# A change to a kernel

A Trainium2 kernel in raw Bass. Each change is traced through the code before it is run; then its result is given, and at the end why.

## The inputs

From the reference program:

~~~python
kernel_name = 'mk_prb_d2_jaxref_r8_e58cc0'
~~~

The reference program's inputs, by name, type and shape:

~~~text
L0_attn_x: float32 [1, 2048, 128]
L0_attn_Wkqv: float32 [16, 128, 264]
L0_attn_bkqv: float32 [16, 264]
L0_attn_Wp: float32 [128, 128]
L0_attn_bp: float32 [128]
L0_ffn_Wg: float32 [128, 8]
L0_ffn_We: float32 [8, 128, 128]
L1_attn_gamma: float32 [128]
L1_attn_beta: float32 [128]
L1_attn_W_in: float32 [512, 128]
L1_attn_b_in: float32 [512]
L1_attn_conv_w: float32 [256, 15]
L1_attn_conv_b: float32 [256]
L1_attn_W_x: float32 [40, 256]
L1_attn_W_dt: float32 [256, 8]
L1_attn_b_dt: float32 [256]
L1_attn_A_log: float32 [256, 16]
L1_attn_D_param: float32 [256]
L1_attn_W_out: float32 [128, 256]
L1_attn_b_out: float32 [128]
L1_ffn_Wqkv: float32 [6, 128, 3072]
L1_ffn_q_scale: float32 [6, 64]
L1_ffn_k_scale: float32 [6, 64]
L1_ffn_Wo: float32 [6, 1024, 128]
L1_ffn_ln_g: float32 [6, 128]
L1_ffn_ln_b: float32 [6, 128]
L1_ffn_W1: float32 [6, 128, 682]
L1_ffn_b1: float32 [6, 682]
L1_ffn_W2: float32 [6, 341, 128]
L1_ffn_b2: float32 [6, 128]
~~~

## The kernel

This version passes the check below. Parts that the changes do not touch are left out, as marked.

~~~python
from contextlib import ExitStack
import math
import numpy as np
import concourse.bass as bass
from concourse import mybir
F32 = mybir.dt.float32
BF16 = mybir.dt.bfloat16
ALU = mybir.AluOpType
ACT = mybir.ActivationFunctionType
X_AXIS = mybir.AxisListType.X
P = 128
T = 2048
NT = T // P
# ... lines 14 to 24 left out
L = 6
H = 16
DH = 64
INNER = H * DH
# ... lines 29 to 34 left out
NTILE = L * NT
# ... lines 36 to 45 left out
    def __init__(self, tensor, at=0):
        self.tensor, self.at = tensor, at
# ... lines 48 to 82 left out
def opening_sp(k):
    S, d, s = k.sy, k.d, k.sem
    S.dma_start(k.bqk[:], d["bqk"]).then_inc(s("keys"), 16)
    S.dma_start(k.wkT[:], d["wkT"]).then_inc(s("keys"), 16)
    for q in range(2):
        here = slice(NT // 2 * q, NT // 2 * (q + 1))
# ... lines 89 to 104 left out
def opening_pe(k):
    E, s, ps = k.te, k.sem, k.ps
    def key_bias(h):
        E.matmul(ps[:, 4, h:h + 1], k.wkT[:, h, 0:P], k.bqk[:, h, 0:1], start=True, stop=True, skip_group_check=True)
# ... lines 109 to 119 left out
    for b, heads in zip(HEAD_BANK, THREES):
        if b < 2:
            E.wait_ge(s("turned_out"), 3 + b)
        for i, h in enumerate(heads):
            mm = E.matmul(ps[:, b, i * (P + 1):(i + 1) * (P + 1)], k.wqT[:, h, :], k.wkT[:, h, :], start=True, stop=True, skip_group_check=True)
# ... lines 125 to 128 left out
    E.matmul(ps[:, 4, H0:2 * H0], k.ones0[:], k.bprod[:], start=True, stop=True, skip_group_check=True).then_inc(s("opening_mm"), 1)
# ... lines 130 to 132 left out
    for b, tiles in zip(TILE_BANK, THREES):
        for i, t in enumerate(tiles):
            mm = E.matmul(ps[:, b, i * NX:(i + 1) * NX], k.xnT[:, t * P:(t + 1) * P], k.wvg[:], start=True, stop=True, skip_group_check=True)
        mm.then_inc(s("opening_mm"), 1)
def opening_act(k):
    A, s, ps = k.ac, k.sem, k.ps
# ... lines 139 to 141 left out
    for q in range(NT // 4):
        A.wait_ge(s("turned"), q + 1)
        A.activation(k.xnT[:, q * 512:(q + 1) * 512], ps[:, q % 2, :], ACT.Copy).then_inc(s("turned_out"), 1)
    A.preload_act_table_set("natural_log_exp_and_others")
    for b, heads in zip(HEAD_BANK, THREES):
# ... lines 147 to 149 left out
        A.activation(k.G[:, h:h + n, :], of[:, :, 0:P], ACT.Copy, scale=P ** -0.5)
        A.activation(k.wvg[:, NV + NE + h:NV + NE + h + n], of[:, :, P], ACT.Copy, scale=P ** -0.5).then_inc(s("G"), 1)
    A.wait_ge(s("opening_mm"), 7)
    A.activation(k.bias[:], ps[:, 4, 0:2 * H0], ACT.Copy, scale=P ** -0.5).then_inc(s("G"), 1)
    A.wait_ge(s("kept"), 48)
    A.activation(k.alog[:], k.alog[:], ACT.Exp).then_inc(s("a_exp"), 1)
    for b, tiles in zip(TILE_BANK, THREES):
        n, t = len(tiles), tiles[0]
        A.wait_ge(s("val"), t // 3 + 1)
        A.activation(k.raw[:, t:t + n, :], ps[:, b, 0:n * NX].rearrange("p (t d) -> p t d", t=n)[:, :, NV:NX], ACT.Copy).then_inc(s("raw"), 1)
# ... lines 160 to 170 left out
    V, s, ps = k.ve, k.sem, k.ps
# ... lines 172 to 270 left out
class Events:
    def __init__(self, names):
        self.at = {name: i + 1 for i, name in enumerate(names)}
# ... lines 274 to 297 left out
    h, half, part = BATCH[b]
    return b, i, part * KB, KB if is_square(b) else (i + 1) * P
def group_of(b):
    h, half, part = BATCH[b]
# ... lines 302 to 306 left out
for U in range(NU):
    SLOTS.append(("piece", U, 0))
    if step_of(U) in VISITS:
        SLOTS.append(("visit", *VISITS[step_of(U)]))
SLOT_OF = {U: z for z, (what, U, i) in enumerate(SLOTS) if what == "piece"}
# ... lines 312 to 344 left out
    S, d, s = k.sy, k.d, k.sem
# ... lines 346 to 351 left out
    S, s = k.sy, k.sem
    at = u // NS * CH
# ... lines 354 to 357 left out
    A, s = k.ac, k.sem
# ... lines 359 to 380 left out
def unit_state(k, u):
    A, s = k.ac, k.sem
    A.wait_ge(s("scanned"), u + 1)
    A.activation(k.last[:, u % NS, :], k.hx[:, u % 2, :, CH - 1], ACT.Copy).then_inc(s("state"), 1)
# ... lines 385 to 392 left out
def fetch_tile(k, n):
    S, s, b, t, r = k.sy, k.sem, n % 2, n % NT, n % XRING
    S.dma_start(k.xc[:, r, 0:DH], k.xs[:, t + 1, 0:DH]).then_inc(s(f"xc{b}"), 16)
    S.dma_start(k.xc[1:P, r, DH:P], k.xs[0:P - 1, t + 1, DH:P]).then_inc(s(f"xc{b}"), 16)
    S.dma_start(k.xc[0:1, r, DH:P], k.xs[P - 1:P, t, DH:P]).then_inc(s(f"xc{b}"), 16)
def attention_sp(k):
    S, d, s = k.sy, k.d, k.sem
    at = {e: k.ev[e].at for e in k.ev}
    def save_values(heads, half):
        S.wait_ge(s("val"), 6 if half else 3)
        tiles = slice(NTH * half, NTH * (half + 1))
        S.dma_start(k.v_d[heads, half].rearrange("h c a n -> (c a) h n"), k.valL[:, heads, tiles, :].rearrange("p h t v -> p h (t v)")).then_inc(s("vd"), 16)
    def stage_values(b):
        h, half, part = BATCH[b]
# ... lines 407 to 410 left out
    save_values(slice(0, 2), 0)
# ... lines 412 to 414 left out
    save_values(slice(2, H0), 0)
# ... lines 416 to 418 left out
    for U in range(NU):
        b, i, j = *divmod(U, NTH), step_of(U)
        if i == 2 and b + 2 < NB:
            if b == 0:
                S.wait_ge(s("vd"), 32)
                save_values(slice(0, H0), 1)
# ... lines 425 to 443 left out
def attention_pe(k):
    E, s, ps = k.te, k.sem, k.ps
    gated = Count()
    at = {e: k.ev[e].at for e in k.ev}
# ... lines 448 to 458 left out
    def queries(group, c, to):
        t0 = group // H0 * TH + c * 512
        E.matmul(to, k.G[:, group % H0, :], k.xnT[:, t0:t0 + 512], start=True, stop=True, skip_group_check=True).then_inc(s("qp_mm"), 1)
    def experts(t, half, to):
        E.matmul(to, k.xnT[:, t * P:(t + 1) * P], k.we[:, half * 512:(half + 1) * 512], start=True, stop=True, skip_group_check=True).then_inc(s("expert_mm"), 1)
    def scores(U, z):
# ... lines 465 to 468 left out
        if masked is not None:
            o = (nk - P) % 512
            E.matmul(ps[:, r + masked, o:o + P], k.identb[:], k.causal[:], start=True, stop=False, skip_group_check=True)
        for o in range(0, nk, 512):
            w = min(512, nk - o)
            mm = E.matmul(ps[:, r + o // 512, 0:w], k.qp[:, group % 2, i * P:(i + 1) * P], k.xnT[:, k0 + o:k0 + o + w],
                          start=o // 512 != masked, stop=True, skip_group_check=True)
# ... lines 476 to 481 left out
    def visit(what, i, z):
        to = ps[:, 2 * (z % PAIRS):2 * (z % PAIRS) + 2, :]
# ... lines 484 to 487 left out
        elif what == "out":
            E.wait_ge(s("half_act"), at["act"]["sa0"])
            for t in range(NTH):
                mm = E.matmul(to[:, t // 4, t % 4 * P:(t % 4 + 1) * P], k.saT[:, t * P:(t + 1) * P], k.wp, start=True, stop=True, skip_group_check=True)
# ... lines 492 to 509 left out
        else:
            E.wait_ge(s("half_pool"), at["pool"][f"gate{2 * i + 1}"])
            for c in range(4):
                t0 = (4 * i + c) * P
                for a in range(ET):
                    mm = E.matmul(to[:, 0, c * P:(c + 1) * P], k.y0[:, a, t0:t0 + P], k.wout[:, a, :], start=a == 0, stop=a == ET - 1, skip_group_check=True)
# ... lines 516 to 522 left out
    def values(b, steps):
# ... lines 524 to 531 left out
        for f in steps:
# ... lines 533 to 538 left out
            mm = E.matmul(ps[WIN * c:WIN * (c + 1), value_bank(b), WIN * i0:WIN * NTH], k.vb[:, x, NTH * c + f // 4, :], of, start=f < 4, stop=f >= HALF - 4,
                          skip_group_check=True)
        if steps[-1] == HALF - 1:
            mm.then_inc(s("value_mm"), 1)
    def gather(b):
        E.wait_ge(s("ot"), b + 1)
        of = k.oT[:, b % 2, :].rearrange("p (i q v) -> p q i v", q=4, v=DV0)
        for q in range(4):
            mm = E.matmul(ps[WIN * q:WIN * (q + 1), value_bank(b), 256:256 + DV0 * NTH], k.pick[:], of[:, q, :, :], start=True, stop=True, skip_group_check=True)
# ... lines 548 to 560 left out
    for z, (what, U, i) in enumerate(SLOTS):
# ... lines 562 to 571 left out
def attention_dve(k):
    V, s, ps = k.ve, k.sem, k.ps
    ev = k.ev["dve"]
    at = {e: k.ev[e].at for e in k.ev}
# ... lines 576 to 644 left out
    for z, (what, U, i) in enumerate(SLOTS):
# ... lines 646 to 664 left out
def attention_act(k):
    A, s, ps = k.ac, k.sem, k.ps
    ev = k.ev["act"]
    at = {e: k.ev[e].at for e in k.ev}
    def exp(U, z):
        b, i, k0, nk = piece(U)
        r, (h, half, part) = 2 * (z % PAIRS), BATCH[b]
# ... lines 672 to 681 left out
    def experts(t, half, of):
# ... lines 683 to 685 left out
        A.activation(k.xe[:, 4 * half:4 * half + 4, :].rearrange("p e m -> p (e m)"), of, ACT.Copy).then_inc(s("xe"), 1)
    def gathered(b):
        to = k.oL1[:, b] if b < H0 else k.oL2[:, b - H0]
        A.wait_ge(s("pick_mm"), b + 1)
        A.activation(to.rearrange("p i v -> p (i v)"), ps[:, value_bank(b), 256:256 + DV0 * NTH], ACT.Copy).then_inc(s("oL"), 1)
    def visit(what, i, z):
        A.wait_ge(s("half_pe"), at["pe"][f"{what}{i}"])
        banks = ps[:, 2 * (z % PAIRS):2 * (z % PAIRS) + 2, :].rearrange("p a b -> p (a b)")
        if what == "sa":
            ins = A.activation(k.saT, banks, ACT.Copy)
        elif what == "out":
            ins = A.activation(k.sqr.rearrange("p t d -> p (t d)"), banks, ACT.Copy)
        elif what == "mo":
            ins = A.activation(k.mo_out[:, 4 * i:4 * i + 4, :].rearrange("p t d -> p (t d)"), banks[:, 0:512], ACT.Copy)
# ... lines 700 to 704 left out
        elif what == "xd":
            ins = A.activation(k.xd, banks[0:RX, :], ACT.Copy)
# ... lines 707 to 711 left out
        to = k.work[:, a, :]
# ... lines 713 to 723 left out
    def branch(j):
# ... lines 725 to 740 left out
        for n, (J, heads) in enumerate(COMBINE.items()):
# ... lines 742 to 744 left out
    for z, (what, U, i) in enumerate(SLOTS):
# ... lines 746 to 774 left out
def attention_pool(k):
    G, s = k.gp, k.sem
    ev = k.ev["pool"]
    at = {e: k.ev[e].at for e in k.ev}
# ... lines 779 to 786 left out
        for half in range(2):
# ... lines 788 to 826 left out
    def combine(n, h0, h1, done):
        here = slice(FIRST + 2 * NTH * h0, FIRST + 2 * NTH * h1)
        w, total = k.mneg[:, here], k.dsum[:, here]
        o = k.oL2[:, 2 * h0:2 * h1]
        both = o.rearrange("p b i v -> p (b i) v")
# ... lines 832 to 849 left out
    def branch(j):
# ... lines 851 to 885 left out
        for n, (J, (h0, h1)) in enumerate(COMBINE.items()):
# ... lines 887 to 925 left out
def heads_dve(k):
    V, s = k.ve, k.sem
    o = k.oL2.rearrange("p (h w) i v -> p h w i v", w=2)
    for q in range(2):
        to = slice(4 * q, 4 * q + 4)
        V.tensor_tensor(k.sa[:, to, :, :].rearrange("p g h v -> p h g v"), o[:, :, 0, to, :], bcast(k.rec0[:, :, to], 3, DV0), ALU.mult).then_inc(s("sa"), 1)
def residual_dve(k, acc_from):
    V, s, here = k.ve, k.sem, k.acc[:, NTH:NT, :]
    V.wait_ge(s("acc"), NT)
    for q in range(2):
        V.wait_ge(s("out_mm"), q + 1)
        V.tensor_tensor(here[:, 4 * q:4 * q + 4, :], here[:, 4 * q:4 * q + 4, :], acc_from[:, q, :].rearrange("p (t d) -> p t d", d=P), ALU.add).then_inc(s("out_sum"), 1)
def centre_dve(k):
    V, s = k.ve, k.sem
    here, xn, st = k.acc[:, NTH:NT, :], k.xn[:, NTH:NT, :], k.st[:, :, 0:NTH]
    V.wait_ge(s("out_sum"), 2)
    V.tensor_reduce(st[:, 0, :], here, X_AXIS, ALU.add).then_inc(s("v"), k.v.up())
    V.wait_ge(s("v"), k.v.n)
    V.tensor_scalar(st[:, 1, :], st[:, 0, :], -1.0 / P, None, ALU.mult).then_inc(s("v"), k.v.up())
    V.wait_ge(s("v"), k.v.n)
    V.tensor_tensor(xn, here, bcast(st[:, 1, :], 2, P), ALU.add).then_inc(s("ln_centred"), 1)
def variance_dve(k):
    V, s, st = k.ve, k.sem, k.st[:, :, 0:NTH]
    V.wait_ge(s("ln_squared"), 1)
    V.tensor_reduce(st[:, 2, :], k.sqr, X_AXIS, ALU.add).then_inc(s("v"), k.v.up())
    V.wait_ge(s("v"), k.v.n)
    V.tensor_scalar(st[:, 3, :], st[:, 2, :], 1.0 / P, EPS, ALU.mult, ALU.add).then_inc(s("v"), k.v.up())
    V.wait_ge(s("v"), k.v.n)
    V.reciprocal(st[:, 0, :], st[:, 3, :]).then_inc(s("v"), k.v.up())
    V.wait_ge(s("v"), k.v.n)
    V.tensor_scalar(st[:, 2, :], st[:, 0, :], -EPS, 1.0 + EPS, ALU.mult, ALU.add).then_inc(s("ln_var"), 1)
def normal_dve(k):
    V, s = k.ve, k.sem
    xn, st = k.xn[:, NTH:NT, :], k.st[:, :, 0:NTH]
    V.wait_ge(s("ln_std"), 3)
    V.tensor_tensor(xn, xn, bcast(st[:, 3, :], 2, P), ALU.mult).then_inc(s("ln_done"), 1)
    V.wait_ge(s("ln_done"), 1)
    V.tensor_tensor(k.hat, xn, bcast(st[:, 2, :], 2, P), ALU.mult).then_inc(s("hat"), 1)
def conv_dve(k, a, t):
    V, s = k.ve, k.sem
    x, y = k.mxp[a], k.mu[:, a, :]
    if t == 0:
        V.wait_ge(s("padded"), 1)
        V.wait_ge(s("in_out"), 2 * IN_ORDER.index(a) + 2)
        ins = V.tensor_scalar(y, x[:, 0:TH], k.taps[:, a, 0:1], k.cols[:, 6 + a:7 + a], ALU.mult, ALU.add)
    else:
        V.wait_ge(s("v"), k.conv_at)
        ins = V.scalar_tensor_tensor(y, x[:, t:t + TH], k.taps[:, a, t:t + 1], y, ALU.mult, ALU.add)
    if t < KC - 1:
        ins.then_inc(s("v"), k.v.up())
        k.conv_at = k.v.n
    else:
        ins.then_inc(s("conv"), 1)
LAST_STEP = NTILE + 7
LAST_FOUR = NTILE // 4 - 1
FIRST_UNIT = 23
CHUNK_STEPS = NS + 2
def unit_step(u):
    u -= UNITS // 2
    return FIRST_UNIT + u // NS * CHUNK_STEPS + u % NS
def units(n):
    return [u for u in range(UNITS // 2, UNITS) if unit_step(u) == n]
def chunk_first(c):
    return unit_step(c * NS)
def chunk_out(c):
    return unit_step(c * NS + NS - 1) + 2
LATER = range(NCH // 2, NCH)
CHUNK_LOAD = {chunk_first(c) - 3: c for c in LATER}
CHUNK_BEGIN = {chunk_first(c) - 2: c for c in LATER}
CHUNK_OUT = {chunk_out(c): c for c in LATER}
CHUNK_SAVE = {chunk_out(c) + 1: c for c in LATER}
CHUNK_LATE = {chunk_first(c) + 4: c for c in LATER}
def pair_table():
    table = {("side", -3): 3, ("side", -2): 2, ("q", 0): 0, ("k", 0): 1, ("turn_sa", 0): 2, ("out", 0): 0, ("side", -1): 3, ("q", 1): 1, ("k", 1): 2,
             ("rows_q", 0): 0, ("rows_k", 0): 3, ("scores", 0): 1}
    x, y, z, w = 0, 3, 2, 1
    for n in range(LAST_STEP):
        table.update({("q", n + 2): x, ("k", n + 2): y, ("side", n): z, ("rows_q", n + 1): x, ("rows_k", n + 1): y, ("late", n): z, ("extra", n): z,
                      ("scores", n + 1): x, ("mix0", n): w, ("mix1", n): y})
        if n == NTILE + 4:
            table["down_last", 0] = w
# ... lines 1007 to 1013 stand in the diff
    return (what[0], m) if 0 <= m < NTILE // 4 else (None, m)
def new_frame(n):
    return n % FRAME == 0 and n % NT != 0
def frames(n):
    return n // NT * (NT // FRAME - 1) + n % NT // FRAME
def halos(n):
    return n - n // NT
def load_projections(k, l):
# ... lines 1022 to 1028 stand in the diff
    return 1 if l == 0 else 1 + FRAME * (l - 1) + f + 1
def transformer_sp(k):
    S, d, s = k.sy, k.d, k.sem
    def load_layer(l):
        if l >= 2:
            S.wait_ge(s("k_mm"), NT * (l - 1))
        else:
            S.wait_ge(s("saved"), 16)
        load_projections(k, l)
        S.wait_ge(s("tab"), tables_up_to(l - 1, FRAME - 1))
        S.dma_start(k.qks[:].rearrange("p a b -> p (a b)"), d["qks"][l].partition_broadcast(P)).then_inc(s("qks"), 16)
    def load_forward(l):
        b = l % 2
        if l >= 2:
            S.wait_ge(s("down_mm"), NT // 4 * (l - 1))
        S.dma_start(k.w1[:, b, :], d["lw1"][l]).then_inc(s(f"wf{b}"), 16)
        for j, (o, w) in enumerate(FCH):
            S.dma_start(k.w2[0:w, b, j, :], d["lw2"][l, o:o + w, :]).then_inc(s(f"wf{b}"), 16)
        S.dma_start(k.colA[:, b, :], d["cols1"][l]).then_inc(s(f"wf{b}"), 16)
        S.dma_start(k.w2[FI - 256:FI - 255, b, 2, :], d["lb2"][l].unsqueeze(0)).then_inc(s(f"wf{b}"), 16)
    def next_tile(n):
        t = n % NT
        if n >= XRING:
            S.wait_ge(s("mixed"), 2 * (n - XRING + 2))
        if n >= NT:
            S.wait_ge(s("layer_x"), NT // 4 * (n // NT - 1) + t // 4 + 1)
        elif n >= NTH:
            S.wait_ge(s("copied"), 1)
        fetch_tile(k, n)
    def fetch_four(m, a, b):
        t = 4 * m % NT
        S.wait_ge(s("ys"), 4 * m + b)
        if m:
            S.wait_ge(s("xf_turned"), m)
        S.dma_start(k.xf[:, a:b, 0:DH], k.ys[:, t + 1 + a:t + 1 + b, 0:DH]).then_inc(s("xf"), 16)
        S.dma_start(k.xf[1:P, a:b, DH:P], k.ys[0:P - 1, t + 1 + a:t + 1 + b, DH:P]).then_inc(s("xf"), 16)
        S.dma_start(k.xf[0:1, a:b, DH:P], k.ys[P - 1:P, t + a:t + b, DH:P]).then_inc(s("xf"), 16)
    def keys_before(n):
        b = n % PRING
        S.wait_ge(s(f"xc{n % 2}"), 48 * (n // 2 + 1))
        if n >= PRING:
            S.wait_ge(s("mixed"), 2 * (n - PRING + 1))
        if n:
            S.dma_start(k.xp[0:WIN, b, :], k.xc[P - WIN:P, (n - 1) % XRING, :]).then_inc(s(f"xp{n % PRING}"), 16)
        S.dma_start(k.xp[WIN:P, b, :], k.xc[0:P - WIN, n % XRING, :]).then_inc(s(f"xp{n % PRING}"), 16)
    def load_chunk(c):
        at = slice((c - NCH // 2) * CH, (c - NCH // 2 + 1) * CH)
        S.wait_ge(s("decay"), NS * c)
        S.wait_ge(s("du_b"), NS * c)
        S.dma_start(k.dl(c), k.delta_d[:, :, at]).then_inc(s("chunk"), 16)
        S.dma_start(k.du(c), k.mu_d[:, :, at]).then_inc(s("chunk"), 16)
    def load_late(c):
        i = c - NCH // 2
        if i:
            S.wait_ge(s("mo_mm"), i)
            S.wait_ge(s("mo_saved"), 16 * i)
        S.dma_start(k.yg[:], k.mz_d[:, :, i * CH:(i + 1) * CH]).then_inc(s("late"), 16)
        S.dma_start(k.mo[:], k.acc_d[:, 2 * c:2 * c + 2, :]).then_inc(s("late"), 16)
    def save_chunk(c):
        i = c - NCH // 2
        S.wait_ge(s("mo"), i + 1)
        S.dma_start(k.sum_d[:, 2 * i:2 * i + 2, :], k.mo[:]).then_inc(s("mo_saved"), 16)
    def save_gates():
        S.wait_ge(s("in_out"), 4 * ET)
        S.dma_start(k.mz_d, k.mz).then_inc(s("saved"), 16)
    def save_sum():
        S.wait_ge(s("rest_sum"), 1)
        S.dma_start(k.acc_d, k.acc[:]).then_inc(s("bc_saved"), 16)
    def save_convolved():
        S.wait_ge(s("mu"), ET)
        S.dma_start(k.mu_d, k.mu).then_inc(s("saved"), 16)
    def save_factors():
        S.wait_ge(s("xd_out"), 2)
        S.dma_start(k.bc_d[:, TH:T], k.xd[R:RX, :]).then_inc(s("bc_saved"), 16)
    def save_rates():
# ... lines 1104 to 1111 left out
    for n in range(NTILE + 1):
# ... lines 1113 to 1122 left out
        if n % NT == (6 if n < NT else 2) and n // NT + 1 < L:
            load_layer(n // NT + 1)
        if n % NT == 8 and n // NT + 1 < L:
            load_forward(n // NT + 1)
        if n + 2 < NTILE:
            keys_before(n + 2)
        if n + 4 < NTILE:
            next_tile(n + 4)
        if n == NTILE - 1:
            fetch_four(LAST_FOUR, 0, 3)
        elif n == NTILE:
            fetch_four(LAST_FOUR, 3, 4)
        elif n % 4 == 0 and n:
            fetch_four(n // 4 - 1, 0, 4)
        if n == 4:
            load_forward(0)
        if n == 5:
            save_sum()
            save_gates()
        if n == max(SILU_STEPS):
            save_convolved()
        if n == FACTOR_STEP + 1:
            save_factors()
        if n == max(RATE_STEPS) + 1:
            save_rates()
            S.wait_ge(s("bc_saved"), 64)
            S.wait_ge(s("saved"), 32)
    S.wait_ge(s("mo_saved"), 16 * NCH // 2)
    S.wait_ge(s("k_mm"), NT * (L - 1))
    S.dma_start(k.accf[:, 0:NT // 2, :], k.acc_d[:, 0:NT // 2, :]).then_inc(s("acc_back"), 16)
    S.dma_start(k.accf[:, NT // 2:NT, :], k.sum_d).then_inc(s("acc_back"), 16)
def transformer_pe(k):
    E, s, ps = k.te, k.sem, k.ps
    held = {}
    def pair(key, *until):
        p = k.pair[key]
        for name, value in held.get(p, ()):
            E.wait_ge(s(name), value)
        held[p] = until
        return ps[:, 2 * p:2 * p + 2, :]
    def project(what, n, *until):
        l = n // NT
        at = ("q", "k").index(what) * INNER
        to = pair((what, n), *until)
        E.wait_ge(s("xcT"), n + 1)
        E.wait_ge(s(f"wqk{l % 2}"), 16 * (l // 2 + 1))
        for c in range(2):
            mm = E.matmul(to[:, c, :], k.xcT[:, n % 4, :], k.wqk[l % 2][:, at + 512 * c:at + 512 * (c + 1)], start=True, stop=True)
        mm.then_inc(s(what + "_mm"), 1)
    def turn_rows(what, n):
        to = pair(("rows_" + what, n), *((what + "T", n + 1),) if what == "q" or (n + 1) % FRAME == 0 else (("halo", halos(n + 1)),))
        E.wait_ge(s("normal_" + what), n + 1)
        w = 0 if what == "q" else 1
        for j in range(8):
            mm = E.transpose(to[:, j // 4, j % 4 * P:(j % 4 + 1) * P], k.rot[:, n % 2, w, 0, j * P:(j + 1) * P], k.ident[:])
        mm.then_inc(s(f"rows_{what}"), 1)
    def score_half(n, half, to):
        for j in range(4 * half, 4 * half + 4):
            for w in range(4):
                for o in range(2):
                    mm = E.matmul(to[WIN * w:WIN * (w + 1), o, j * DH:(j + 1) * DH], k.qT[o * DH:(o + 1) * DH, j, WIN * w:WIN * (w + 1)],
                                  k.kT[o * DH:(o + 1) * DH, n % 2, j, WIN * w:WIN * w + DH], start=False, stop=True, skip_group_check=True)
        return mm
    def scores_first(n):
        to = pair(("scores", n), ("weighed", n + 1))
        for w in range(4):
            for o in range(2):
                here, of = slice(o * DH, (o + 1) * DH), o * DH + (WIN if w else 0)
                E.matmul(to[WIN * w:WIN * (w + 1), o, :], k.identb[here, of:of + WIN], k.band[here, 0 if n % NT == 0 else 1, :], start=True, stop=False,
                         skip_group_check=True)
        E.wait_ge(s("qT"), n + 1)
        E.wait_ge(s("kT"), n + 1)
        if halos(n):
            E.wait_ge(s("halo"), halos(n))
        score_half(n, 0, to)
# ... lines 1198 to 1206 stand in the diff
                mm = E.matmul(to[:, o, j * P:(j + 1) * P], k.wvT[at, 4 * half + j, :], k.wo[at, 4 * half + j, :], start=True, stop=True, skip_group_check=True)
        mm.then_inc(s("fold_mm"), 1)
    def mix(n):
        to = [pair((f"mix{i}", n), ("mixT", 2 * n + i + 1)) for i in range(2)]
        E.wait_ge(s("prT"), n + 1)
        E.wait_ge(s(f"xp{n % PRING}"), 32 * (n // PRING + 1) - (0 if n % PRING else 16))
        prT = k.prT[:].rearrange("p (c a q) -> p c a q", a=2, q=WIN)
        for half in range(2):
            for w in range(4):
                at = slice(WIN * w, WIN * (w + 1))
                of = k.xc[at, n % XRING, :] if half == 0 else k.xp[at, n % PRING, :]
                mm = E.matmul(to[w // 2][:, w % 2, :], of, prT[at, :, 1 - half, :], start=half == 0, stop=half == 1, skip_group_check=True)
                if half == 1 and w % 2 == 1:
                    mm.then_inc(s("mixed"), 1)
    def side(n):
        until = []
        if n >= 1:
            until.append(("ys", n))
        if n + 3 < NTILE:
            until.append(("xcT", n + 4))
        if new_frame(n + 1) and n + 1 < NTILE:
# ... lines 1228 to 1233 stand in the diff
            E.transpose(to[:, 1, 0:P], k.xc[:, (n + 3) % XRING, :], k.ident[:]).then_inc(s("xc_turned"), 1)
        if new_frame(n + 1) and n + 1 < NTILE:
            E.wait_ge(s("kT"), n + 1)
            E.matmul(to[:, 1, P:3 * P], k.turn[:], k.kT[:, n % 2, :, P:KW], start=True, stop=True, skip_group_check=True).then_inc(s("halo_mm"), 1)
        if n in CHUNK_OUT:
            E.wait_ge(s("y_gated"), CHUNK_OUT[n] - NCH // 2 + 1)
            for t in range(2):
                for a in range(ET):
# ... lines 1242 to 1251 stand in the diff
    def turn_normal(m, to):
        E.wait_ge(s("xf_normal"), m + 1)
        for t in range(4):
            mm = E.transpose(to[:, 1, t * P:(t + 1) * P], k.xf[:, t, :], k.ident[:])
        mm.then_inc(s("xf_turned"), 1)
    def up(m, j, to):
        o, w = FCH[j]
        E.wait_ge(s("xfT"), m + 1)
        l = m // (NT // 4)
        E.wait_ge(s(f"wf{l % 2}"), 96 * (l // 2 + 1))
        E.matmul(to[0:w, 0, :], k.w1[:, l % 2, FI + o:FI + o + w], k.xfT[:], start=True, stop=True)
        E.matmul(to[0:w, 1, :], k.w1[:, l % 2, o:o + w], k.xfT[:], start=True, stop=True).then_inc(s("up_mm"), 1)
    def down(m, to):
        E.wait_ge(s("hv"), 3 * m + 3)
        for t in range(4):
            for j, w in enumerate(FROWS):
                mm = E.matmul(to[:, 0, t * P:(t + 1) * P], k.hv[0:w, j, t * P:(t + 1) * P], k.w2[0:w, m // (NT // 4) % 2, j, :], start=j == 0, stop=j == 2,
                              skip_group_check=True)
        mm.then_inc(s("down_mm"), 1)
    def down_last(j):
        w = FROWS[j]
        to = pair(("down_last", 0)) if j == 0 else ps[:, 2 * k.pair["down_last", 0]:2 * k.pair["down_last", 0] + 2, :]
        E.wait_ge(s("hv"), 3 * LAST_FOUR + j + 1)
        for t in range(4):
            mm = E.matmul(to[:, 0, t * P:(t + 1) * P], k.hv[0:w, j, t * P:(t + 1) * P], k.w2[0:w, (L - 1) % 2, j, :], start=j == 0 and t == 0, stop=j == 2,
                          skip_group_check=True)
        if j == 2:
            mm.then_inc(s("down_mm"), 1)
    def forward(n):
        what, m = forward_step(n)
        if n >= NTILE + 4:
            if what:
                j = int(what[2])
                up(m, j, pair(("extra", n), ("hv", 3 * m + j + 1)))
            down_last(n - NTILE - 4)
        elif n % 4 == 2:
            until = [("xfT", m + 1)] if what else []
            if m >= 1:
                until.append(("layer_x", m))
            to = pair(("extra", n), *until) if until else None
            if m >= 1:
                down(m - 1, to)
            if what:
                turn_normal(m, to)
        elif what:
            j = int(what[2])
            up(m, j, pair(("extra", n), ("hv", 3 * m + j + 1)))
    def project_q(n):
        project("q", n, ("rotated_q", n + 1))
    def project_k(n):
        project("k", n, ("rotated_k", n + 1))
    def turn_heads():
        to = pair(("turn_sa", 0), ("turned_out", TURNED + 2))
        for q in range(2):
            E.wait_ge(s("sa"), q + 1)
            for c in range(4):
                mm = E.transpose(to[:, q, c * P:(c + 1) * P], k.sa[:, 4 * q + c, :, :].rearrange("p h v -> p (h v)"), k.ident[:])
            mm.then_inc(s("turned"), 1)
    def output():
        to = pair(("out", 0), ("out_sum", 2))
        for q in range(2):
            E.wait_ge(s("turned_out"), TURNED + q + 1)
            for c in range(4):
                t = 4 * q + c
                mm = E.matmul(to[:, q, c * P:(c + 1) * P], k.saT[:, t * P:(t + 1) * P], k.wp, start=True, stop=True, skip_group_check=True)
            mm.then_inc(s("out_mm"), 1)
    def turn_hat():
        to = pair(("extra", HAT_STEP), ("turned_out", TURNED + 4))
        E.wait_ge(s("hat"), 1)
        for q in range(2):
            for c in range(4):
                mm = E.transpose(to[:, q, c * P:(c + 1) * P], k.hat[:, 4 * q + c, :], k.ident[:])
            mm.then_inc(s("turned"), 1)
    def project_in(place, n, m):
        to = pair((place, n), ("in_out", 2 * IN_ORDER.index(m) + 2))
# ... lines 1327 to 1329 left out
    def factors(n):
        to = pair(("late", n), ("xd_out", 2))
# ... lines 1332 to 1334 left out
                mm = E.matmul(to[0:RX, q, :], k.wx[:, a, :], k.mu[:, a, q * 512:(q + 1) * 512], start=a == 0, stop=a == ET - 1)
            mm.then_inc(s("xd_mm"), 1)
    def rates(n, a):
        to = pair(("late", n), ("dt_out", a + 1))
        E.wait_ge(s("xd_out"), 2)
        for q in range(2):
            mm = E.matmul(to[:, q, :], k.wdt[:, a * P:(a + 1) * P], k.xd[0:R, q * 512:(q + 1) * 512], start=True, stop=True)
        mm.then_inc(s("dt_mm"), 1)
    side(-3)
    side(-2)
    project_q(0)
    project_k(0)
    turn_heads()
    output()
    project_q(1)
    project_k(1)
    side(-1)
    E.wait_ge(s("fixed"), 32)
    E.wait_ge(s("band"), 1)
    turn_rows("q", 0)
    turn_rows("k", 0)
    scores_first(0)
    scores_second(0)
    for n in range(LAST_STEP):
        if n + 2 < NTILE:
            project_q(n + 2)
            project_k(n + 2)
        if n <= NTILE:
            side(n)
        if n + 1 < NTILE:
            turn_rows("q", n + 1)
            turn_rows("k", n + 1)
        if n in IN_LATE:
            E.wait_ge(s("small"), 80)
            project_in("late", n, IN_LATE[n])
        if n == FACTOR_STEP:
            factors(n)
        if n in RATE_STEPS:
            rates(n, RATE_STEPS[n])
        for place, l, half in FOLDS.get(n, ()):
            fold(place, n, l, half)
        forward(n)
        if n == HAT_STEP:
            turn_hat()
        if n in IN_EXTRA:
            project_in("extra", n, IN_EXTRA[n])
        if n + 1 < NTILE:
            scores_first(n + 1)
        if n < NTILE:
            mix(n)
        if n + 1 < NTILE:
            scores_second(n + 1)
def transformer_act(k):
    A, s, ps = k.ac, k.sem, k.ps
    def pair(*key):
        p = k.pair[key]
        return ps[:, 2 * p:2 * p + 2, :]
    def flat(*key):
        return pair(*key).rearrange("p a b -> p (a b)")
    def lengths(n):
        A.wait_ge(s("squares"), n + 1)
        A.activation(k.lnx[:], k.sx[:, n % 2, :], ACT.Ln, scale=65536.0).then_inc(s("lnx"), 1)
        A.wait_ge(s("lnx"), n + 1)
        if n >= 2:
            A.wait_ge(s("normal_k"), n - 1)
        A.activation(k.rn[:, n % 2, :], k.lnx[:], ACT.Exp, scale=-0.5, bias=k.ln256[:]).then_inc(s("rn"), 1)
    def square(what, n):
        w = 0 if what == "q" else 1
        A.wait_ge(s(what + "_mm"), n + 1)
        if n:
            A.wait_ge(s("summed"), n)
        A.activation(k.sq[:, w, :], flat(what, n), ACT.Square).then_inc(s("sq_" + what), 1)
    def turned_input(n):
        A.wait_ge(s("xc_turned"), n + 1)
        if n >= 4:
            A.wait_ge(s("k_mm"), n - 3)
# ... lines 1411 to 1420 stand in the diff
        A.wait_ge(s("rows_q"), n + 1)
        if n:
            A.wait_ge(s("lscore"), n)
        A.activation(k.qT.rearrange("p j n -> p (j n)"), flat("rows_q", n), ACT.Copy).then_inc(s("qT"), 1)
    def keys_out(n):
        b = n % 2
        of = flat("rows_k", n).rearrange("p (j n) -> p j n", n=P)
        A.wait_ge(s("rows_k"), n + 1)
        if n >= 2:
            A.wait_ge(s("lscore"), n - 1)
        A.activation(k.kT[:, b, :, WIN:KW], of, ACT.Copy).then_inc(s("kT"), 1)
        if (n + 1) % FRAME:
            A.activation(k.kT[:, 1 - b, :, 0:WIN], of[:, :, P - WIN:P], ACT.Copy).then_inc(s("halo"), 1)
    def halo_turned(n):
        A.wait_ge(s("halo_mm"), frames(n))
        A.activation(k.kT[:, n % 2, :, 0:WIN], pair("side", n - 1)[:, 1, P:3 * P].rearrange("p (j n) -> p j n", n=WIN), ACT.Copy).then_inc(s("halo"), 1)
    def probs(n, o):
        of = pair("scores", n)[:, o, :]
        A.wait_ge(s("top_s"), n + 1)
        for j in range(8):
            here = of[:, j * DH:(j + 1) * DH]
            ins = A.activation(here, here, ACT.Exp, bias=k.nmxl[:, n % 2, 8 * o + j:8 * o + j + 1])
        ins.then_inc(s("exp"), 1)
    def mix_out(n, i):
        A.wait_ge(s("mixed"), 2 * n + i + 1)
        if n:
            A.wait_ge(s("fin_mm"), n)
        A.activation(k.mixT[:, :, 2 * i:2 * i + 2, :].rearrange("p c w q -> p w c q"), pair(f"mix{i}", n).rearrange("p w (c q) -> p w c q", q=WIN), ACT.Copy).then_inc(s("mixT"), 1)
    def normal_turned(m):
        A.wait_ge(s("xf_turned"), m + 1)
        if m:
            A.wait_ge(s("up_mm"), 3 * m)
        l = m // (NT // 4)
        A.wait_ge(s(f"wf{l % 2}"), 96 * (l // 2 + 1))
        A.activation(k.xfT[:], pair("extra", 4 * m + 6)[:, 1, :], ACT.Identity, bias=k.colA[:, l % 2, 1:2], scale=k.colA[:, l % 2, 0:1]).then_inc(s("xfT"), 1)
    def gelu(m, j):
        o, w = FCH[j]
        A.wait_ge(s("up_mm"), 3 * m + j + 1)
        if m:
            A.wait_ge(s("down_mm"), m)
        A.activation(k.hv[0:w, j, :], pair("extra", 4 * m + 7 + j)[0:w, 0, :], ACT.Gelu, bias=k.colA[0:w, m // (NT // 4) % 2, 2 + j:3 + j]).then_inc(s("gelu"), 1)
    def turned_heads(q):
        A.wait_ge(s("turned"), TURNED + q + 1)
        A.activation(k.saT[:, q * 512:(q + 1) * 512], pair("turn_sa", 0)[:, q, :], ACT.Copy).then_inc(s("turned_out"), 1)
    def norm_squared():
        A.wait_ge(s("ln_centred"), 1)
        A.activation(k.sqr, k.xn[:, NTH:NT, :], ACT.Square).then_inc(s("ln_squared"), 1)
    def turned_hat(q):
        A.wait_ge(s("turned"), TURNED + 3 + q)
        A.activation(k.mxT[:, q * 512:(q + 1) * 512], pair("extra", HAT_STEP)[:, q, :], ACT.Identity, bias=k.cols[:, 1:2], scale=k.cols[:, 0:1]).then_inc(s("turned_out"), 1)
    def projected_in(place, n, m):
        for q in range(2):
            of = pair(place, n)[:, q, :]
            A.wait_ge(s("in_mm"), 2 * IN_ORDER.index(m) + q + 1)
            if m < ET:
                A.activation(k.mxp[m][:, PAD + q * 512:PAD + (q + 1) * 512], of, ACT.Identity, bias=k.cols[:, 2 + m:3 + m]).then_inc(s("in_out"), 1)
            else:
                A.activation(k.mz[:, m - ET, q * 512:(q + 1) * 512], of, ACT.Silu, bias=k.cols[:, 2 + m:3 + m]).then_inc(s("in_out"), 1)
    def convolved(a):
        A.wait_ge(s("conv"), a + 1)
        A.activation(k.mu[:, a, :], k.mu[:, a, :], ACT.Silu).then_inc(s("mu"), 1)
    def factors(n):
        for q in range(2):
            A.wait_ge(s("xd_mm"), q + 1)
            A.activation(k.xd[:, q * 512:(q + 1) * 512], pair("late", n)[0:RX, q, :], ACT.Copy).then_inc(s("xd_out"), 1)
    def rates(n, a):
        A.wait_ge(s("saved"), 32)
        A.wait_ge(s("dt_mm"), a + 1)
        A.activation(k.delta[:, a, :], flat("late", n), ACT.Identity, bias=k.cols[:, 8 + a:9 + a]).then_inc(s("dt_out"), 1)
    def softplus(a):
        A.wait_ge(s("dt_out"), a + 1)
        if a:
            A.wait_ge(s("delta"), a)
        to = k.dec[:, 0:TH]
        A.activation(to, k.delta[:, a, :], ACT.Abs).then_inc(s("dt_abs"), 1)
        A.wait_ge(s("dt_abs"), a + 1)
        A.activation(to, to, ACT.Exp, scale=-1.0).then_inc(s("a"), k.a.up())
        A.wait_ge(s("a"), k.a.n)
        A.activation(to, to, ACT.Ln, bias=1.0).then_inc(s("log1p"), 1)
    turned_input(0)
    turned_input(1)
    square("q", 0)
    square("k", 0)
    A.wait_ge(s("prepared"), 1)
    turned_heads(0)
    turned_heads(1)
    lengths(0)
    square("q", 1)
    square("k", 1)
    turned_input(2)
    queries_out(0)
    keys_out(0)
    lengths(1)
    for n in range(LAST_STEP):
        if 1 <= n <= NTILE:
            mix_out(n - 1, 0)
            mix_out(n - 1, 1)
        if n + 2 < NTILE:
            square("q", n + 2)
            square("k", n + 2)
        if n < NTILE:
            probs(n, 0)
            probs(n, 1)
        if n == 0:
# ... lines 1525 to 1530 stand in the diff
        if new_frame(n + 1) and n + 1 < NTILE:
            halo_turned(n + 1)
        if n + 1 < NTILE:
            queries_out(n + 1)
            keys_out(n + 1)
        for u in units(n + 1):
            A.wait_ge(s("chunk"), 32 * (u // NS - NCH // 2 + 1))
            unit_decay(k, u)
        if n in IN_LATE:
            projected_in("late", n, IN_LATE[n])
        if n == FACTOR_STEP:
            factors(n)
        if n in RATE_STEPS:
            rates(n, RATE_STEPS[n])
        for place, l, half in FOLDS.get(n, ()):
            folded(place, n, l, half)
        what, m = forward_step(n)
        if what == "turn_normal":
            normal_turned(m)
        elif what:
            if n < NTILE:
                A.preload_act_table_set("gelu_and_others")
            gelu(m, int(what[2]))
        if n == HAT_STEP:
            turned_hat(0)
            turned_hat(1)
        if n in IN_EXTRA:
            projected_in("extra", n, IN_EXTRA[n])
        if n in SILU_STEPS:
            convolved(SILU_STEPS[n])
        if what and what != "turn_normal" and n < NTILE - 1 or IN_EXTRA.get(n, 0) >= ET:
            A.preload_act_table_set("natural_log_exp_and_others")
        if n + 2 < NTILE:
            lengths(n + 2)
        if n in RATE_STEPS:
            softplus(RATE_STEPS[n])
def transformer_dve(k):
    V, s, ps = k.ve, k.sem, k.ps
    def pair(*key):
        p = k.pair[key]
        return ps[:, 2 * p:2 * p + 2, :]
    def heads(*key):
        return pair(*key).rearrange("p a (h d) -> p (a h) d", d=DH)
    def top(n):
        V.wait_ge(s("lscore"), n + 1)
        V.tensor_reduce(k.nmxl[:, n % 2, :], heads("scores", n), X_AXIS, ALU.max, negate=True).then_inc(s("top_s"), 1)
    def weigh(n):
        V.wait_ge(s("exp"), 2 * n + 2)
        V.tensor_reduce(k.suml[:], heads("scores", n), X_AXIS, ALU.add).then_inc(s("v"), k.v.up())
        V.wait_ge(s("v"), k.v.n)
        V.reciprocal(k.recl[:], k.suml[:]).then_inc(s("v"), k.v.up())
        V.wait_ge(s("v"), k.v.n)
        V.tensor_tensor(k.pr[:].rearrange("p (h d) -> p h d", d=DH), heads("scores", n), bcast(k.recl[:], 2, DH), ALU.mult).then_inc(s("weighed"), 1)
        V.wait_ge(s("weighed"), n + 1)
        if n:
            V.wait_ge(s("mixed"), 2 * n)
        V.transpose(k.prT[:], k.pr[:]).then_inc(s("prT"), 1)
    def rotate(what, n):
        w = 0 if what == "q" else 1
        V.wait_ge(s("tab"), tables_up_to(n // NT, n % FRAME))
        V.wait_ge(s("sq_" + what), n + 1)
        if n >= 2:
            V.wait_ge(s("rows_" + what), n - 1)
        V.tensor_tensor(k.rot[:, n % 2, w, :, :].rearrange("p c (h d) -> p c h d", d=DH), bcast(heads(what, n), 1, 2),
                        bcast(k.tab[:, n % FRAME, 2 * w:2 * w + 2, :], 2, H), ALU.mult).then_inc(s("rotated_" + what), 1)
    def sum_squares(n):
        V.wait_ge(s("sq_q"), n + 1)
        V.wait_ge(s("sq_k"), n + 1)
        V.tensor_reduce(k.ss[:], k.sq.rearrange("p w (h d) -> p (w h) d", d=DH), X_AXIS, ALU.add).then_inc(s("summed"), 1)
        V.wait_ge(s("summed"), n + 1)
        if n >= 2:
            V.wait_ge(s("rn_better"), n - 1)
        V.tensor_scalar(k.sx[:, n % 2, :], k.ss[:], 1e-24, None, ALU.max).then_inc(s("squares"), 1)
    def finish(n):
        l, t = n // NT, n % NT
# ... lines 1606 to 1608 left out
        V.tensor_tensor(k.ys[:, t + 1, :], k.xs[:, t + 1, :], pair("side", n + 1)[:, 0, 0:P], ALU.add).then_inc(s("ys"), 1)
    def chunk_sum(c):
        i = c - NCH // 2
        V.wait_ge(s("late"), 32 * (i + 1))
        V.wait_ge(s("mo_mm"), i + 1)
        V.tensor_tensor(k.mo[:], k.mo[:], pair("side", chunk_out(c))[:, 0, P:3 * P].rearrange("p (t d) -> p t d", t=2), ALU.add).then_inc(s("mo"), 1)
# ... lines 1615 to 1671 left out
    for n in range(LAST_STEP):
# ... lines 1673 to 1694 left out
        if n == 1:
            normal_dve(k)
            V.wait_ge(s("turned"), TURNED + 2)
            V.memset(k.hv[DH:DH + WIN, 2, :], 1.0)
# ... lines 1699 to 1719 left out
def transformer_pool(k):
# ... lines 1721 to 1732 left out
    def gate(c):
        G.wait_ge(s("y_sum"), NS * (c + 1))
        G.wait_ge(s("late"), 32 * (c - NCH // 2 + 1))
        G.tensor_tensor(k.yg[:], k.yg[:], k.ym(c), ALU.mult).then_inc(s("y_gated"), 1)
    def add(what, n):
        w, (a, b) = 0 if what == "q" else 1, (k.rot[:, n % 2, 0 if what == "q" else 1, c, :].rearrange("p (h d) -> p h d", d=DH) for c in range(2))
        G.wait_ge(s("rotated_" + what), n + 1)
        G.tensor_tensor(a[:, :, 0:DH // 2], a[:, :, 0:DH // 2], b[:, :, DH // 2:DH], ALU.add)
        G.tensor_tensor(a[:, :, DH // 2:DH], a[:, :, DH // 2:DH], b[:, :, 0:DH // 2], ALU.add).then_inc(s("added_" + what), 1)
# ... lines 1742 to 1751 left out
    def normal(what, n):
        w = 0 if what == "q" else 1
        of = k.rot[:, n % 2, w, 0, :].rearrange("p (h d) -> p h d", d=DH)
        G.wait_ge(s("rn_better"), n + 1)
        G.wait_ge(s("added_" + what), n + 1)
        G.tensor_tensor(of, of, bcast(k.rn[:, n % 2, H * w:H * (w + 1)], 2, DH), ALU.mult).then_inc(s("normal_" + what), 1)
# ... lines 1758 to 1788 left out
    tables(0, slice(0, FRAME))
# ... lines 1790 to 1802 left out
    for n in range(LAST_STEP):
# ... lines 1804 to 1835 left out
        if f < FRAME and 1 <= l < L:
            tables(l, slice(f, f + 1))
def transformer_out(k, out):
    S, s = k.sy, k.sem
# ... lines 1840 to 1843 left out
def build(nc, d, out):
    k = Kernel(nc, d, out)
    with ExitStack() as ctx:
        def sb(name, shape, dt=F32, c=ctx):
            return c.enter_context(nc.sbuf_tensor(name, shape, dt))
        k.ps = ctx.enter_context(nc.psum_tensor("ps", [P, 8, 512], F32))
# ... lines 1850 to 1853 left out
        k.last, k.tail, k.half = sb("last", [P, NS, ET]), sb("tail", [P, ET, PAD]), sb("half", [P, 1])
# ... lines 1855 to 1862 left out
        k.rotary, k.qks, k.turn = sb("rotary", [P, FRAME, 4, DH]), sb("qks", [P, 4, DH]), sb("turn", [P, P])
        k.wp, k.rec0 = sb("wp", [P, P])[:], sb("rec0", [P, H0, NTH])[:]
        k.v_d = nc.dram_tensor("values_scratch", [H0, 2, 4, WIN, NTH * DV0], F32).ap()
        with ExitStack() as c:
# ... lines 1867 to 1900 left out
            k.ev = {e: Events(names) for e, names in HALF_EVENTS.items()}
# ... lines 1902 to 1912 left out
        k.wqk.append(sb("wqk1", [P, 2 * INNER])[:])
        k.wvT, k.wo, k.wvo = sb("wvT", [P, 8, P]), sb("wo", [P, 8, P]), sb("wvo", [P, 2, H, P])
        with ExitStack() as c:
# ... lines 1916 to 1918 left out
            k.mxT = k.wvo[:, 1, 0:8, :].rearrange("p a b -> p (a b)")
# ... lines 1920 to 1938 left out
            k.tab, k.band = sb("tab", [P, FRAME, 4, DH], c=c), sb("band", [P, 2, 512], BF16, c=c)
# ... lines 1940 to 1958 left out
def constants():
# ... lines 1960 to 1963 left out
    half = np.arange(0, DH, 2, dtype=np.float64)
    freq = np.tile(1.0 / 10000.0 ** (half / DH), 2)
    base = np.tile((half + 0.4 * DH) / (1.4 * DH), 2)
    pos = np.arange(FRAME * P, dtype=np.float64)[:, None] - FRAME * P // 2
    scale = base[None, :] ** (pos / (WIN // 2))
    sign = np.where(np.arange(DH) < DH // 2, -1.0, 1.0)
    cos, sin = np.cos(pos * freq), np.sin(pos * freq) * sign
    swap = lambda x: np.concatenate([x[:, DH // 2:], x[:, :DH // 2]], 1)
    rotary = np.stack([8 * cos * scale, swap(8 * sin * scale), cos / scale, swap(sin / scale)], 1)
    c["rotary"] = rotary.reshape(FRAME, P, 4, DH).transpose(1, 0, 2, 3).astype(np.float32)
    phi = -FRAME * P * freq
    turn = np.zeros((2 * DH, 2 * DH))
    fac = base ** (FRAME * P / (WIN // 2))
    for h in range(2):
        for f in range(DH):
            o = h * DH
            turn[o + f, o + f] = np.cos(phi[f]) * fac[f]
            turn[o + (f + DH // 2) % DH, o + f] = sign[f] * np.sin(phi[f]) * fac[f]
# ... lines 1982 to 1984 left out
    i, j = q % WIN, np.arange(DH)[None, :]
    keep = (j <= i + WIN) & (j >= i)
    rows = [np.where(keep & ((j >= WIN) | (q % DH >= WIN)), 0.0, -1e30), np.where(keep, 0.0, -1e30)]
    c["band"] = np.stack([np.tile(x, (1, 8)) for x in rows], 1).astype(np.float32)
    return c
def kernel(**inputs):
    import concourse.bacc as bacc
    from concourse.bass_utils import run_bass_kernel_spmd
    a = {k: np.asarray(v) for k, v in inputs.items()}
    wkqv, bkqv = a["L0_attn_Wkqv"], a["L0_attn_bkqv"]
    host = constants()
    host.update({
# ... lines 1997 to 2003 left out
    host.update({
# ... lines 2005 to 2009 left out
    b1 = np.zeros((L, P, 6), np.float32)
    for j, (o, w) in enumerate(FCH):
        b1[:, :w, j] = a["L1_ffn_b1"][:, FI + o:FI + o + w]
        b1[:, :w, 3 + j] = a["L1_ffn_b1"][:, o:o + w]
    host.update({
# ... lines 2015 to 2020 left out
    for name, v in host.items():
# ... lines 2022 to 2027 left out
~~~

## The check

Each version is built for the chip and then run in the instruction-level simulator with its race detector on. The run must end, and the outputs must be finite and agree with the reference within bounds. A version can fail by a data race, a semaphore race, a deadlock, NaN or inf, wrong values, a read of memory that it has not written, or a refusal by the build. The simulator fills memory that was never written with NaN and refuses most reads of bytes that still belong to an earlier tile.

## Change 1, to the kernel above

~~~diff
--- before.py
+++ after.py
@@ -1007,7 +1007,9 @@
         x, y, z, w = z, w, y, x
     return table
 FOLDS = {0: (("late", 0, 0), ("extra", 0, 1))}
-FOLDS.update({NT * (l - 1) + 8 + half: (("late", l, half),) for l in range(1, L) for half in range(2)})
+FOLD_STEPS = {NT * (l - 1) + 8 + j: (l, j) for l in range(1, L) for j in range(8)}
+def folds_up_to(l):
+    return 2 + 8 * l
 def forward_step(n):
     what = (("up1", 8), ("up2", 9), ("turn_normal", 6), ("up0", 7))[n % 4]
     m = (n - what[1]) // 4
@@ -1022,7 +1024,7 @@
     S, d, s, b = k.sy, k.d, k.sem, l % 2
     if l:
         S.dma_start(k.wqk[b], d["lwqk"][l, :, :]).then_inc(s(f"wqk{b}"), 16)
-        S.wait_ge(s("fold_mm"), 2 * l)
+        S.wait_ge(s("fold_mm"), folds_up_to(l - 1))
     S.dma_start(k.wvT[:], d["lwvT"][l].rearrange("(j p) n -> p j n", p=P)).then_inc(s("wvo"), 16)
     S.dma_start(k.wo[:], d["lwo"][l].rearrange("(j p) n -> p j n", p=P)).then_inc(s("wvo"), 16)
 def tables_up_to(l, f):
@@ -1198,9 +1200,16 @@
     def scores_second(n):
         p = k.pair["scores", n]
         score_half(n, 1, ps[:, 2 * p:2 * p + 2, :]).then_inc(s("lscore"), 1)
+    def fold_two(n, to):
+        l, j = FOLD_STEPS[n]
+        E.wait_ge(s("wvo"), 32 * (l + 1))
+        for o in range(2):
+            at = slice(o * DH, (o + 1) * DH)
+            mm = E.matmul(to[:, o, 3 * P:4 * P], k.wvT[at, j, :], k.wo[at, j, :], start=True, stop=True, skip_group_check=True)
+        mm.then_inc(s("fold_mm"), 1)
     def fold(place, n, l, half):
-        to = pair((place, n), ("folded", 2 * l + half + 1))
-        E.wait_ge(s("wvo"), 32 * (l + 1))
+        to = pair((place, n), ("folded", half + 1))
+        E.wait_ge(s("wvo"), 32)
         for j in range(4):
             for o in range(2):
                 at = slice(o * DH, (o + 1) * DH)
@@ -1228,6 +1237,9 @@
             until.append(("halo", halos(n + 1)))
         if n in CHUNK_OUT:
             until.append(("mo", CHUNK_OUT[n] - NCH // 2 + 1))
+        if n in FOLD_STEPS:
+            l, j = FOLD_STEPS[n]
+            until.append(("folded", folds_up_to(l - 1) + j + 1))
         to = pair(("side", n), *until)
         if n + 3 < NTILE:
             E.wait_ge(s(f"xc{(n + 3) % 2}"), 48 * ((n + 3) // 2 + 1))
@@ -1242,10 +1254,12 @@
                     mm = E.matmul(to[:, 0, (1 + t) * P:(2 + t) * P], k.yg[:, a, t * P:(t + 1) * P], k.wout[:, a, :], start=a == 0, stop=a == ET - 1,
                                   skip_group_check=True)
             mm.then_inc(s("mo_mm"), 1)
+        if n in FOLD_STEPS:
+            fold_two(n, to)
         if n >= 1:
             l = (n - 1) // NT
             E.wait_ge(s("mixT"), 2 * n)
-            E.wait_ge(s("folded"), 2 * l + 2)
+            E.wait_ge(s("folded"), folds_up_to(l))
             for c in range(H):
                 mm = E.matmul(to[:, 0, 0:P], k.mixT[:, c, :, :].rearrange("p w q -> p (w q)"), k.wvo[:, l % 2, c, :], start=c == 0, stop=c == H - 1, skip_group_check=True)
             mm.then_inc(s("fin_mm"), 1)
@@ -1411,10 +1425,15 @@
         if new_frame(n - 2):
             A.wait_ge(s("halo_mm"), frames(n - 2))
         A.activation(k.xcT[:, n % 4, :], pair("side", n - 3)[:, 1, 0:P], ACT.Copy).then_inc(s("xcT"), 1)
-    def folded(place, n, l, half):
-        A.wait_ge(s("fold_mm"), 2 * l + half + 1)
+    def folded_two(n):
+        l, j = FOLD_STEPS[n]
+        A.wait_ge(s("fold_mm"), folds_up_to(l - 1) + j + 1)
         if l >= 2:
             A.wait_ge(s("fin_mm"), NT * (l - 1))
+        to = k.wvo[:, l % 2, :, :].rearrange("p (o j) n -> p o j n", o=2)[:, :, j, :]
+        A.activation(to, pair("side", n)[:, :, 3 * P:4 * P], ACT.Copy).then_inc(s("folded"), 1)
+    def folded(place, n, l, half):
+        A.wait_ge(s("fold_mm"), half + 1)
         to = k.wvo[:, l % 2, :, :].rearrange("p (o j) n -> p o j n", o=2)[:, :, 4 * half:4 * half + 4, :]
         A.activation(to, pair(place, n).rearrange("p o (j n) -> p o j n", n=P), ACT.Copy).then_inc(s("folded"), 1)
     def queries_out(n):
@@ -1525,6 +1544,8 @@
             norm_squared()
         if n + 3 < NTILE:
             turned_input(n + 3)
+        if n in FOLD_STEPS:
+            folded_two(n)
         for u in units(n):
             if u // NS + 1 < NCH:
                 unit_state(k, u)
~~~

### Trace

1. The diff in order.
 - `FOLD_STEPS` replaces the two-step folds of layers 1 to 5 with eight steps each. `folds_up_to(l)` is 2 + 8l.
 - `load_projections` waits `fold_mm` at `folds_up_to(l - 1)` before reloading wvT and wo.
 - PE gains `fold_two`, writing `to[:, o, 3 * P:4 * P]` of a side pair for o = 0, 1. `fold` now serves layer 0 only.
 - `side` adds `("folded", ...)` to its pair's release list, calls `fold_two`, and changes the `folded` wait before the final product.
 - ACT gains `folded_two`, reading columns 384 to 511 of both side banks into wvo. `folded` becomes layer 0 only.
 - The ACT loop calls `folded_two(n)` after `turned_input(n + 3)`.

2. Do the counts agree? Layer 0 gives two increments at step 0. For l=1 the steps are 8 to 15, and `folds_up_to(0) + j + 1` gives 3 to 10. For l=2 the steps are 24 to 31, giving 11 to 18. For l=5 they are 72 to 79, giving 35 to 42. Folds are issued in step order and each adds one, so the targets are exact. At n=17 the final product has l=1 and waits `folded` at 10, whose last increment belongs to step 15. The counts close.

3. Can the load or the pair rotation deadlock? `load_layer(1)` is at SP step 6 and waits `fold_mm` 2, met at step 0; `fold_two` at step 8 waits `wvo` 64. `load_layer(2)` is at step 18 and waits `fold_mm` 10, met at PE step 15. For l=2, `folded_two` waits `fin_mm` 16, and at step 24 the PE has already issued those products. The release `folded` of step n is produced by ACT in its own iteration n, behind waits on earlier PE work and the fold itself. The printed waits form no cycle.

4. Are the columns and operands legal? Bank 0 of the side pair holds 0:128 (final product) and 128:384 (chunk output); bank 1 holds 0:128 (transpose) and 128:384 (halo). Columns 384:512 are unused in both, so no bytes overlap. Each fold is [128, 128] fp32 within one bank, with K=64 rows at 0 or 64, and the two row tiles go to different banks. `start=True` clears written bits over the whole bank, as the Trainium skill's PSUM page states, but each group in these banks is complete before the next begins on PE, so no partial sum is lost.

5. Does wvo get the right slots? `rearrange("p (o j) n -> p o j n", o=2)[:, :, j, :]` takes slots o*8+j, matching the old half slices. Layer 1 writes `wvo[:, 1]`, which `mxT` aliases until its readers finish. The lines fixing IN_EXTRA are left out, and the old fold also began at step 8, so nothing is concluded there.

6. Byte overlap is not the only question: is a bank touched by two engines at once? The Trainium skill's PSUM page says that any two engines on one bank × quadrant at the same time collide, disjoint columns included, and that the hardware does not arbitrate. Thus each new access needs ordering per bank.

7. Bank 1, PE against ACT, at n=8. PE in `side(8)` issues `E.transpose(to[:, 1, 0:P], k.xc[:, (n + 3) % XRING, :], ...).then_inc(s("xc_turned"), 1)`, raising `xc_turned` to 12. With no wait on ACT's read, it goes on to `fold_two(8, to)`, which waits only `wvo` 64, long met, and writes bank 1, columns 384:512, for o=1. ACT runs `turned_input(11)`: it waits `xc_turned` 12 and `k_mm` 8, then copies `pair("side", n - 3)[:, 1, 0:P]`, which is bank 1 of `pair("side", 8)`, all 128 partitions. Does an earlier ACT wait lie beyond the fold? In iteration 8 ACT has waited `mixed` 16, `q_mm` and `k_mm` 11, and `top_s` 9. The projections precede `side(8)`, and `top_s` 9 needs only `lscore` 9 from PE step 7. None covers the fold.

8. Does the conditional wait in `turned_input` cover it? It reads `if new_frame(n - 2): A.wait_ge(s("halo_mm"), frames(n - 2))`. For `turned_input(n + 3)` that is new_frame(n+1), the case where PE writes the halo product into bank 1 after the transpose. That wait protects exactly this kind of access, but it names `halo_mm`, which is raised before `fold_two`, and no `fold_mm` wait was added. `folded_two(n)` waits `fold_mm` only after `turned_input` has been issued. The pair of accesses is unordered.

9. Bank 0, PE against ACT, at n=8. After `fold_two`, PE waits `mixT` 16 and `folded` at `folds_up_to(0)` = 2, then writes sixteen matmuls into `to[:, 0, 0:P]`. ACT's `folded_two(8)` waits `fold_mm` 3 and reads `[:, :, 3 * P:4 * P]`, bank 0 included. `mixT` 16 comes from `mix_out(7, 1)`, earlier on ACT than `folded_two(8)`, and `folded` 2 dates from step 0. Nothing orders these either. At a middle trip, n=24, the wait is `folded` 10 while the fold concerned gives 11: the same. At n=79 it is 34 against 42, so the last trip is exposed as well.

10. The DVE side, briefly: `finish` reads bank 0 of the side pair after the final product, while `folded_two` may still read bank 0. The printed part of `finish` shows no wait on `folded`. At chunk steps, `chunk_sum` waits `mo_mm` and reads bank 0, while a fold issued after `mo_mm` can write it; whether another wait intervenes is in omitted lines.

11. Ranking. The arithmetic, slots, reload guards and waits hold up, and a value fault would need an unseen line. The transpose read against the fold in bank 1, and the fold read against the final product in bank 0, are unordered at every fold step from 8 onward. A detector that tracks PSUM by bank should report one of them at about step 8. The forecast is a data race in the form of a PSUM bank conflict; the remaining doubt is whether both accesses are treated as conflicting despite disjoint columns.

Verdict before the run: it fails with a data race (chance of passing: 7 in 100).

### Result

The version failed with a data race.

~~~text
PsumBankConflict: PSUM bank conflict (core 0): Activation READ(ps) and the earlier PE WRITE(ps) both use PSUM bank 5, partitions 0-31, and nothing orders them: the earlier instruction is PE instruction #3923 and engine Activation is only synchronized with PE instructions through #3921.
Prior Instruction I-12493 :  PE Matmult out=[dt.float32@ps_set+2944:[[4096, 128], [1, 128]]] in=[dt.float32@wo_set+65536:[[1024, 64], [1, 128]], dt.float32@wvT_set+65536:[[1024, 64], [1, 128]]] start_tensor_calc=True stop_tensor_calc=True tile_size=(64, 128) tile_position=(64, 0)  update:S[s_fold_mm]++1
Current Instruction I-26224 : ACT Activation wait:S[s_k_mm]>=8 out=[dt.float32@area_set+24036:[[24164, 128], [1, 128]]] in=[dt.float32@ps_set+2560:[[4096, 128], [1, 128]], 0, 1, 0] func=ActivationFunctionType.Copy  update:S[s_xcT]++1
~~~

## Trying a fix

Steps 7 and 8 found it: PE #3923 is `fold_two`'s o=1 matmul, and `turned_input` reads bank 5 synchronized only through #3921. Steps 9 and 10 name the bank 0 twins. Folding and draining before every other reader and the later products orders all of them.

~~~diff
--- before.py
+++ after.py
@@ -1208,4 +1208,5 @@
             mm = E.matmul(to[:, o, 3 * P:4 * P], k.wvT[at, j, :], k.wo[at, j, :], start=True, stop=True, skip_group_check=True)
         mm.then_inc(s("fold_mm"), 1)
+        E.wait_ge(s("folded"), folds_up_to(l - 1) + j + 1)
     def fold(place, n, l, half):
         to = pair((place, n), ("folded", half + 1))
@@ -1248,4 +1249,6 @@
             E.wait_ge(s("kT"), n + 1)
             E.matmul(to[:, 1, P:3 * P], k.turn[:], k.kT[:, n % 2, :, P:KW], start=True, stop=True, skip_group_check=True).then_inc(s("halo_mm"), 1)
+        if n in FOLD_STEPS:
+            fold_two(n, to)
         if n in CHUNK_OUT:
             E.wait_ge(s("y_gated"), CHUNK_OUT[n] - NCH // 2 + 1)
@@ -1255,6 +1258,4 @@
                                   skip_group_check=True)
             mm.then_inc(s("mo_mm"), 1)
-        if n in FOLD_STEPS:
-            fold_two(n, to)
         if n >= 1:
             l = (n - 1) // NT
@@ -1535,4 +1536,6 @@
             mix_out(n - 1, 0)
             mix_out(n - 1, 1)
+        if n in FOLD_STEPS:
+            folded_two(n)
         if n + 2 < NTILE:
             square("q", n + 2)
@@ -1545,6 +1548,4 @@
         if n + 3 < NTILE:
             turned_input(n + 3)
-        if n in FOLD_STEPS:
-            folded_two(n)
         for u in units(n):
             if u // NS + 1 < NCH:
~~~

ACT now waits for `fold_mm` before `turned_input`, and PE waits for `folded` before the chunk and final products, so both banks are ordered for ACT and DVE. The new risk is a deadlock. `side` already waits for `mixT` 2n, and `folded_two` directly follows that copy on ACT, so no wait on `top_s` is added. ACT now also depends on the `xc` loads before its squares; the omitted SP lines leave a modest doubt. Chance of passing: 86 in 100.

The patched version passed the check.

The run confirms that the patched version is free of the reported conflict and of a deadlock; it was not run on a chip. The patch cures the fault and keeps the eight-step folds. It gives up overlap: PE holds its later products until `folded_two` has copied, and ACT's squares wait behind the fold. No run tested the bank 0 wait alone, so its need rests on step 9's reading of the code and not on a run. The forecast's doubt about the `xc` loads rested on left-out SP lines.

## Why change 1 failed

The rule that decides the case is the one on the PSUM page of the Trainium skill: two engines must be ordered per bank and quadrant, whatever columns they use. Before the change, PE's only later write to bank 1 within `side` was the halo product, and the `halo_mm` wait put it before ACT's read.

On a chip, the PSUM page says that an overlap raises `PSUM_COLLISION` and that colliding reads mostly return wrong data, so a chip would be harmed if the two accesses overlap in time.

The trace in hindsight. The forecast was right, and by the real cause. Steps 7 and 8 decided it, and step 6 supplied the bank rule. The counts 12, 8, 10 against 11, and 34 against 42 recompute correctly.

"Long met" for `wvo` 64 in step 7 was a guess, not needed for the finding. The doubt in step 11 about disjoint columns is settled: they count as a conflict.

Step 9's bank 0 fault was not reported, since the run stopped at a conflict in bank 1 of the pair. The patched version orders it as well, by the `folded` wait at the end of `fold_two`. Steps 5 and 10 rested partly on left-out lines. For step 10, the patched version's `folded` wait comes before the chunk and final products. `chunk_sum` waits for `mo_mm` and so reads after the fold has been copied; the wait that should put `finish` after the final product is in left-out lines.

To carry over. When new work is packed into unused columns of a PSUM bank that another engine reads or writes in the same quadrant, check that each such access is ordered before or after the new one; disjoint columns do not order them.
